# A change to a kernel

A Trainium2 kernel in raw Bass. Each change is traced through the code before it is run; then its result is given, and at the end why.

## The inputs

From the reference program:

~~~python
kernel_name = 'mk_adj_preln_d2_adj_r2_b6dfd7'
~~~

The reference program's inputs, by name, type and shape:

~~~text
x: float32 [32, 256, 128]
adj: float32 [32, 256, 256]
nodemask: float32 [32, 256]
L0_gnn_weight: float32 [5, 128, 128]
L0_gnn_w_ih: float32 [384, 128]
L0_gnn_w_hh: float32 [384, 128]
L0_gnn_b_ih: float32 [384]
L0_gnn_b_hh: float32 [384]
L1_gnn_weight: float32 [128, 128]
L1_gnn_bias: float32 [128]
~~~

## The kernel

This version passes the check below.

~~~python
import concourse.bass as bass
from concourse import mybir
from contextlib import ExitStack
def build(nc, x, adj, nodemask, w_msg, w_ih, w_hh, b_ih, b_hh, w_conv, b_conv, out):
    F32 = mybir.dt.float32
    F32R = mybir.dt.float32r
    ALU = mybir.AluOpType
    ACT = mybir.ActivationFunctionType
    AX = mybir.AxisListType
    B, N, D = x.shape
    L = w_msg.shape[0]
    P = 128
    K = N // P
    GB = 2
    T = GB * K
    COLS = T * P
    CH = 4
    ROUNDS = B // (GB * CH)
    STEPS = L * CH
    LAST = (L - 1) * CH
    ALL = STEPS * ROUNDS
    EPS = 1e-5
    NQ = 3
    x_v = x.rearrange("b n d -> (b n) d").rearrange("(g t p) d -> g p t d", t=T, p=P)
    out_v = out.rearrange("b n d -> (b n) d").rearrange("(g t p) d -> g p t d", t=T, p=P)
    adj_v = adj.rearrange("b n j -> (b n) j").rearrange("(g t p) j -> g p t j", t=T, p=P)
    ctx = ExitStack()
    with ctx:
        def sb(name, shape, dt=F32):
            return ctx.enter_context(nc.sbuf_tensor(name, shape, dt))
        def per_chain(name, shape, dt=F32, n=CH):
            return [sb(f"{name}{i}", shape, dt) for i in range(n)]
        def bank(name):
            return ctx.enter_context(nc.psum_tensor(name, [P, COLS], F32))
        def sem(name):
            return ctx.enter_context(nc.semaphore(name))
        ident = sb("ident", [P, P])
        minus_half = sb("minus_half", [P, 2 * T])
        eps = sb("eps", [P, 2 * T])
        w_conv_f = sb("w_conv_f", [P, P])
        n_mask_rows = B * K
        small_rows = sb("small_rows", [n_mask_rows + 2 * NQ, P])
        small_cols = sb("small_cols", [P, n_mask_rows + 2 * NQ])
        mask_cols = small_cols[:, 0:n_mask_rows]
        b_ih_cols = small_cols[:, n_mask_rows:n_mask_rows + NQ]
        b_hh_cols = small_cols[:, n_mask_rows + NQ:n_mask_rows + 2 * NQ]
        b_rz = sb("b_rz", [P, 2])
        b_out = sb("b_out", [P, T, P])
        u_hi = sb("u_hi", [P, L, NQ * P], F32R)
        u_lo = sb("u_lo", [P, L, NQ * P], F32R)
        v_hi = sb("v_hi", [P, NQ * P], F32R)
        v_lo = sb("v_lo", [P, NQ * P], F32R)
        c_hi = sb("c_hi", [P, P], F32R)
        c_lo = sb("c_lo", [P, P], F32R)
        h = per_chain("h", [P, COLS])
        h_hi = per_chain("h_hi", [P, COLS], F32R)
        h_lo = per_chain("h_lo", [P, COLS], F32R)
        h_end_all = sb("h_end_all", [P, CH * COLS])
        h_end = [h_end_all[:, c * COLS:(c + 1) * COLS] for c in range(CH)]
        n_hi = per_chain("n_hi", [P, T, P], F32R)
        n_lo = per_chain("n_lo", [P, T, P], F32R)
        edge = per_chain("edge", [P, T, N], F32R)
        h0 = per_chain("h0", [P, T, P])
        adj_a = per_chain("adj_a", [P, T, N], n=2)
        adj_b = per_chain("adj_b", [P, T, N])
        x2 = per_chain("x2", [P, T, P])
        h2_all = sb("h2_all", [P, 2 * COLS])
        h2 = [h2_all[:, i * COLS:(i + 1) * COLS].rearrange("p (t d) -> p t d", t=T) for i in range(2)]
        h2_hi = per_chain("h2_hi", [P, T, P], F32R)
        h2_lo = per_chain("h2_lo", [P, T, P], F32R)
        at_hi = per_chain("at_hi", [P, GB, K, N], F32R)
        at_lo = per_chain("at_lo", [P, GB, K, N], F32R)
        g_hi, g_lo = ([a[c][:, 0, :, :].rearrange("p k n -> p (k n)") for c in range(CH)] for a in (at_hi, at_lo))
        W3 = NQ * P
        w_ih_rows = h_end_all[:, 0:W3].rearrange("p (q e) -> p q e", q=NQ)
        w_hh_rows = h_end_all[:, W3:2 * W3].rearrange("p (q e) -> p q e", q=NQ)
        w_ih_t = h_end_all[:, 2 * W3:3 * W3]
        w_msg_rows = h_end_all[:, 3 * W3:3 * W3 + L * P].rearrange("p (l e) -> p l e", l=L)
        w_msg_t = h2_all[:, 0:L * P]
        p_hi = per_chain("p_hi", [P, COLS], F32R, n=2)
        p_lo = per_chain("p_lo", [P, COLS], F32R, n=2)
        r_g = per_chain("r_g", [P, COLS], n=2)
        z_g = per_chain("z_g", [P, COLS], n=2)
        cand = per_chain("cand", [P, COLS], n=2)
        zh = per_chain("zh", [P, COLS], n=2)
        st1 = per_chain("st1", [P, T, 6])
        st2 = per_chain("st2", [P, T, 6])
        mv1 = per_chain("mv1", [P, 2, T])
        mv2 = per_chain("mv2", [P, 3, T])
        spare = sb("spare", [P, 1])
        inv1 = per_chain("inv1", [P, T])
        inv2 = per_chain("inv2", [P, 2 * T])
        ps_hn = [bank("ps_hn0"), bank("ps_hn1")]
        ps_r, ps_z, ps_in, ps_p, ps_t, ps_x = (bank(n) for n in ("ps_r", "ps_z", "ps_in", "ps_p", "ps_t", "ps_x"))
        in_x1 = [sem(f"in_x1_{c}") for c in range(CH)]
        in_a1 = [sem(f"in_a1_{c}") for c in range(CH)]
        in_x2 = [sem(f"in_x2_{c}") for c in range(CH)]
        in_a2 = [sem(f"in_a2_{c}") for c in range(CH)]
        stored = [sem(f"stored_{c}") for c in range(CH)]
        in_w, in_msg, in_small, in_bias = sem("in_w"), sem("in_msg"), sem("in_small"), sem("in_bias")
        t_ready, p_ready, r_ready, z_ready, gates_ready = (
            sem(n) for n in ("t_ready", "p_ready", "r_ready", "z_ready", "gates_ready"))
        hend_t, adj_t, g_ready, y_ready = (sem(n) for n in ("hend_t", "adj_t", "g_ready", "y_ready"))
        t_hi, p_split_hi, r_done, z_done, n_done = (
            sem(n) for n in ("t_hi", "p_split_hi", "r_done", "z_done", "n_done"))
        h_hi_done = sem("h_hi_done")
        n_hi_first = sem("n_hi_first")
        h2_hi_done, at_hi_done, g_hi_done, y_done = (
            sem(n) for n in ("h2_hi_done", "at_hi_done", "g_hi_done", "y_done"))
        t_lo, p_split_lo, rhn_done, cand_done, zn_done, h_done = (
            sem(n) for n in ("t_lo", "p_split_lo", "rhn_done", "cand_done", "zn_done", "h_done"))
        st1_done, mv1_done, ln1_done, h0_done, edge_done = (
            sem(n) for n in ("st1_done", "mv1_done", "ln1_done", "h0_done", "edge_done"))
        adj_summed = sem("adj_summed")
        x2_done, st2_done, mv2_done, ln2_done, h2_done, at_lo_done, g_lo_done = (
            sem(n) for n in ("x2_done", "st2_done", "mv2_done", "ln2_done", "h2_done", "at_lo_done", "g_lo_done"))
        zh_done = sem("zh_done")
        h_lo_done = sem("h_lo_done")
        h_first, n_lo_first, ve1_done, inv1_done, ve2_done, inv2_done, x3_done, h2_lo_done, out_done = (
            sem(n) for n in ("h_first", "n_lo_first", "ve1_done", "inv1_done", "ve2_done", "inv2_done",
                             "x3_done", "h2_lo_done", "out_done"))
        ident0, ident_done, const_done = sem("ident0"), sem("ident_done"), sem("const_done")
        wt_ready, wt_act, wt_dve, u_ready, u_hi_done, u_lo_done = (
            sem(n) for n in ("wt_ready", "wt_act", "wt_dve", "u_ready", "u_hi_done", "u_lo_done"))
        SECOND = ([("h", c, 0) for c in range(CH)] + [("a", c, b) for c in range(CH) for b in range(GB)]
                  + [("g", 0, 0), ("g", 1, 0), ("y", 0, 0), ("g", 2, 0), ("y", 1, 0), ("g", 3, 0), ("y", 2, 0),
                     ("y", 3, 0)])
        assert len(SECOND) == STEPS
        SUM_ADJ, NORM2_STATS, NORM2, SPLIT_H2, ADD_BIAS = 0, 4, 7, 8, 11
        NORM1_STATS, NORM1, EDGES = 11, 14, 16
        class Round:
            def __init__(self, eng, r, first=None, last=None):
                self.eng, self.r = eng, r
                self.least, self.most = (r, r) if first is None else (first, last)
                self.base, self.counts, self.seen = {}, {}, {}
            def step(self, k):
                return 0 <= self.least * STEPS + k and self.most * STEPS + k < ALL
            def group(self, d):
                return 0 <= self.least + d and self.most + d < ROUNDS
            def value(self, per_round, count):
                if isinstance(self.r, int):
                    return self.r * per_round + count
                if not self.least * per_round + count > 0: import traceback; print("ZERO", per_round, count, traceback.extract_stack()[-3].lineno)
                if per_round not in self.base:
                    self.base[per_round] = self.eng.snap(self.r * per_round)
                key = per_round, count
                if key not in self.counts:
                    self.counts = {key: self.eng.snap(self.base[per_round] + count)}
                return self.counts[key]
            def wait(self, s, per_round, count):
                if self.most * per_round + count > 0 and count > self.seen.get(id(s), (s, count - 1))[1]:
                    self.seen[id(s)] = s, count
                    self.eng.wait_ge(s, self.value(per_round, count))
        def rounds(eng, body):
            body(Round(eng, -1))
            body(Round(eng, 0))
            with eng.Fori(1, ROUNDS - 1) as r:
                body(Round(eng, r, 1, ROUNDS - 2))
            body(Round(eng, ROUNDS - 1))
            body(Round(eng, ROUNDS))
        block = ctx.enter_context(nc.Block())
        @block.sync
        def _(sp):
            sp.dma_start(small_rows[0:n_mask_rows, :],
                         nodemask.rearrange("b (k p) -> (b k) p", p=P)).then_inc(in_small, 16)
            sp.dma_start(small_rows[n_mask_rows:n_mask_rows + NQ, :],
                         b_ih.rearrange("(q p) -> q p", p=P)).then_inc(in_small, 16)
            sp.dma_start(small_rows[n_mask_rows + NQ:n_mask_rows + 2 * NQ, :],
                         b_hh.rearrange("(q p) -> q p", p=P)).then_inc(in_small, 16)
            sp.dma_start(w_ih_rows, w_ih.rearrange("(q p) e -> p q e", p=P)).then_inc(in_w, 16)
            sp.dma_start(w_hh_rows, w_hh.rearrange("(q p) e -> p q e", p=P)).then_inc(in_w, 16)
            sp.dma_start(w_msg_rows, w_msg.rearrange("l d e -> d l e")).then_inc(in_msg, 16)
            def body(q):
                r = q.r
                if q.group(+1):
                    for c in range(CH):
                        q.wait(h_first, CH, c + 1)
                        sp.dma_start(h0[c][:], x_v[(r + 1) * CH + c]).then_inc(in_x1[c], 16)
                    for c in range(2):
                        q.wait(edge_done, CH, CH + c - 1)
                        sp.dma_start(adj_a[c][:], adj_v[(r + 1) * CH + c]).then_inc(in_a1[c], 16)
                if q.least == -1:
                    sp.dma_start(w_conv_f[:], w_conv).then_inc(in_bias, 16)
                    for t in range(T):
                        sp.dma_start(b_out[:, t, :],
                                     b_conv.rearrange("(o d) -> o d", o=1).broadcast_to((P, P))).then_inc(in_bias, 16)
                if q.group(0):
                    for c in range(CH):
                        q.wait(at_lo_done, GB * CH, -GB * CH + GB * (c + 1))
                        sp.dma_start(adj_b[c][:], adj_v[r * CH + c]).then_inc(in_a2[c], 16)
                if q.group(+1):
                    for c in range(2, CH):
                        q.wait(edge_done, CH, CH + c - 1)
                        sp.dma_start(adj_a[c - 2][:], adj_v[(r + 1) * CH + c]).then_inc(in_a1[c], 16)
                for c in range(CH + 1):
                    if q.group(-1) and c < CH:
                        q.wait(out_done, CH, -CH + c + 1)
                        sp.dma_start(out_v[(r - 1) * CH + c], x2[c][:]).then_inc(stored[c], 16)
                    if q.group(0) and c > 0:
                        q.wait(stored[c - 1], 16, 0)
                        sp.dma_start(x2[c - 1][:], x_v[r * CH + c - 1]).then_inc(in_x2[c - 1], 16)
            rounds(sp, body)
            for c in range(CH):
                sp.wait_ge(stored[c], 16 * ROUNDS)
        @block.tensor
        def _(pe):
            pe.wait_ge(ident_done, 1)
            pe.wait_ge(in_w, 32)
            for i in range(NQ):
                nc.tensor.transpose(ps_r[:, i * P:(i + 1) * P], w_ih_rows[:, i, :], ident[:])
            for i in range(NQ):
                last = nc.tensor.transpose(ps_z[:, i * P:(i + 1) * P], w_hh_rows[:, i, :], ident[:])
            last.then_inc(wt_ready, 1)
            pe.wait_ge(in_msg, 16)
            for l in range(L):
                ps = ps_in if l < 4 else ps_p
                last = nc.tensor.transpose(ps[:, l % 4 * P:(l % 4 + 1) * P], w_msg_rows[:, l, :], ident[:])
            last.then_inc(wt_ready, 1)
            pe.wait_ge(in_small, 48)
            n = n_mask_rows + 2 * NQ
            nc.tensor.transpose(ps_t[:, 0:n], small_rows[:], ident[0:n, 0:n]).then_inc(wt_ready, 1)
            pe.wait_ge(wt_act, 2)
            pe.wait_ge(wt_dve, 1)
            for l in range(L):
                if l >= 2:
                    pe.wait_ge(u_lo_done, l - 1)
                nc.tensor.matmul(ps_hn[l % 2][:, 0:NQ * P], w_msg_t[:, l * P:(l + 1) * P], w_ih_t,
                                 start=True, stop=True).then_inc(u_ready, 1)
            def mm3(o, w_hi, w_lo, m_hi, m_lo, start, stop):
                nc.tensor.matmul(o, w_hi, m_hi, start=start, stop=False)
                nc.tensor.matmul(o, w_hi, m_lo, start=False, stop=False)
                return nc.tensor.matmul(o, w_lo, m_hi, start=False, stop=stop)
            def gate_h(o, i, c, stop):
                w = slice(i * P, (i + 1) * P)
                return mm3(o[:], v_hi[:, w], v_lo[:, w], h_hi[c][:], h_lo[c][:], True, stop)
            def gate_m(o, i, l, k, start):
                w = slice(i * P, (i + 1) * P)
                return mm3(o[:], u_hi[:, l, w], u_lo[:, l, w], p_hi[k % 2][:], p_lo[k % 2][:], start, True)
            def hn_and_r(q, k):
                l, c = k // CH, k % CH
                if l:
                    q.wait(h_hi_done, LAST, k - CH + 1)
                    q.wait(h_lo_done, LAST, k - CH + 1)
                else:
                    q.wait(t_hi, STEPS, k + 1)
                    q.wait(t_lo, STEPS, k + 1)
                q.wait(rhn_done, STEPS, k - 1)
                gate_h(ps_hn[k % 2], 2, c, True)
                q.wait(r_done, STEPS, k)
                gate_h(ps_r, 0, c, False)
                q.wait(p_split_hi, STEPS, k + 1)
                q.wait(p_split_lo, STEPS, k + 1)
                gate_m(ps_r, 0, l, k, False).then_inc(r_ready, 1)
            def z_and_in(q, k):
                l, c = k // CH, k % CH
                q.wait(z_done, STEPS, k)
                gate_h(ps_z, 1, c, False)
                gate_m(ps_z, 1, l, k, False).then_inc(z_ready, 1)
                q.wait(cand_done, STEPS, k)
                gate_m(ps_in, 2, l, k, True).then_inc(gates_ready, 1)
            def aggregate(q, k):
                c = k % CH
                if k % STEPS < CH:
                    e = k // STEPS * CH + c + 1
                    q.wait(n_hi_first, CH, e)
                    q.wait(n_lo_first, CH, e)
                    q.wait(edge_done, CH, e)
                else:
                    q.wait(t_hi, STEPS, k + 1)
                    q.wait(t_lo, STEPS, k + 1)
                q.wait(p_split_hi, STEPS, k)
                q.wait(p_split_lo, STEPS, k)
                for b in range(GB):
                    for i in range(K):
                        t = b * K + i
                        o = ps_p[:, b * N:(b + 1) * N]
                        nc.tensor.matmul(o, n_hi[c][:, t, :], edge[c][:, t, :], start=(i == 0), stop=False)
                        last = nc.tensor.matmul(o, n_lo[c][:, t, :], edge[c][:, t, :],
                                                start=False, stop=(i == K - 1))
                last.then_inc(p_ready, 1)
            def transposes(q, k):
                c = k % CH
                if k % STEPS < CH:
                    q.wait(h0_done, CH, k // STEPS * CH + c + 1)
                else:
                    q.wait(h_done, STEPS, k - CH + 1)
                q.wait(t_hi, STEPS, k)
                q.wait(t_lo, STEPS, k)
                for t in range(T):
                    src = h0[c][:, t, :] if k % STEPS < CH else h[c][:, t * P:(t + 1) * P]
                    last = nc.tensor.transpose(ps_t[:, t * P:(t + 1) * P], src, ident[:])
                last.then_inc(t_ready, 1)
            def bank_x_read(q, k):
                kind, c, b = SECOND[k]
                if kind == "h":
                    q.wait(x2_done, CH, -CH + c + 1)
                elif kind == "a":
                    q.wait(at_hi_done, GB * CH, -GB * CH + GB * c + b + 1)
                    q.wait(at_lo_done, GB * CH, -GB * CH + GB * c + b + 1)
                elif kind == "g":
                    q.wait(g_hi_done, CH, -CH + c + 1)
                    q.wait(g_lo_done, CH, -CH + c + 1)
                else:
                    q.wait(y_done, CH, -CH + c + 1)
            def second_conv(q, k):
                kind, c, b = SECOND[k]
                if k:
                    bank_x_read(q, k - 1)
                else:
                    q.wait(y_done, CH, -CH)
                if kind == "h":
                    q.wait(h_done, STEPS, -CH + c + 1)
                    for t in range(T):
                        last = nc.tensor.transpose(ps_x[:, t * P:(t + 1) * P],
                                                   h_end[c][:, t * P:(t + 1) * P], ident[:])
                    last.then_inc(hend_t, 1)
                elif kind == "a":
                    q.wait(in_a2[c], 16, 0)
                    for i in range(K):
                        for n in range(K):
                            last = nc.tensor.transpose(
                                ps_x[:, i * N + n * P:i * N + (n + 1) * P],
                                adj_b[c][:, b * K + n, i * P:(i + 1) * P], ident[:])
                    last.then_inc(adj_t, 1)
                elif kind == "g":
                    q.wait(h2_hi_done, CH, -CH + c + 1)
                    q.wait(h2_lo_done, CH, -CH + c + 1)
                    for b in range(GB):
                        for i in range(K):
                            last = mm3(ps_x[:, b * N:(b + 1) * N],
                                       h2_hi[c][:, b * K + i, :], h2_lo[c][:, b * K + i, :],
                                       at_hi[c][:, b, i, :], at_lo[c][:, b, i, :], i == 0, i == K - 1)
                    last.then_inc(g_ready, 1)
                else:
                    q.wait(g_hi_done, CH, -CH + c + 1)
                    q.wait(g_lo_done, CH, -CH + c + 1)
                    for t in range(T):
                        w = slice(t * P, (t + 1) * P)
                        last = mm3(ps_x[:, w], g_hi[c][:, w], g_lo[c][:, w], c_hi[:], c_lo[:], True, True)
                    last.then_inc(y_ready, 1)
            pe.wait_ge(u_hi_done, L)
            pe.wait_ge(u_lo_done, L)
            pe.wait_ge(wt_act, 3)
            pe.wait_ge(wt_dve, 5)
            def body(q):
                for k in range(STEPS):
                    if q.step(k):
                        hn_and_r(q, k)
                    if q.step(k + 1):
                        aggregate(q, k + 1)
                    if q.step(k):
                        z_and_in(q, k)
                    if q.group(-1):
                        second_conv(q, k)
                    if q.step(k + 2):
                        transposes(q, k + 2)
            rounds(pe, body)
        @block.scalar
        def _(act):
            act.wait_ge(wt_ready, 1)
            nc.scalar.activation(v_hi[:], ps_z[:, 0:NQ * P], ACT.Copy).then_inc(wt_act, 1)
            act.wait_ge(wt_ready, 2)
            nc.scalar.activation(w_msg_t[:, 0:COLS], ps_in[:], ACT.Copy)
            nc.scalar.activation(w_msg_t[:, COLS:L * P], ps_p[:, 0:L * P - COLS], ACT.Copy).then_inc(wt_act, 1)
            for l in range(L):
                act.wait_ge(u_ready, l + 1)
                nc.scalar.activation(u_hi[:, l, :], ps_hn[l % 2][:, 0:NQ * P], ACT.Copy).then_inc(u_hi_done, 1)
            act.wait_ge(in_bias, 16 * (1 + T))
            nc.scalar.activation(c_hi[:], w_conv_f[:], ACT.Copy).then_inc(wt_act, 1)
            act.wait_ge(wt_dve, 4)
            def hi(dst, src):
                return nc.scalar.activation(dst, src, ACT.Copy)
            def leave_bank_x(q, k):
                kind, c, b = SECOND[k]
                if kind == "a":
                    q.wait(adj_t, GB * CH, -GB * CH + GB * c + b + 1)
                    hi(at_hi[c][:, b, :, :].rearrange("p k n -> p (k n)"), ps_x[:]).then_inc(at_hi_done, 1)
                elif kind == "g":
                    q.wait(g_ready, CH, -CH + c + 1)
                    hi(g_hi[c], ps_x[:]).then_inc(g_hi_done, 1)
                elif kind == "y":
                    q.wait(y_ready, CH, -CH + c + 1)
                    q.wait(h2_lo_done, CH, 0)
                    if c >= 2:
                        q.wait(out_done, CH, -CH + c - 1)
                    for t in range(T):
                        last = nc.scalar.activation(h2[c % 2][:, t, :], ps_x[:, t * P:(t + 1) * P], ACT.Copy,
                                                    scale=inv2[c][:, T + t:T + t + 1])
                    last.then_inc(y_done, 1)
            def body(q):
                for k in range(STEPS):
                    c_next = (k + 1) % CH
                    if q.step(k + 1):
                        q.wait(t_ready, STEPS, k + 2)
                        if (k + 1) % STEPS < CH:
                            q.wait(gates_ready, STEPS, k + 2 - CH)
                            hi(h_hi[c_next][:], ps_t[:]).then_inc(t_hi, 1)
                        else:
                            q.wait(p_ready, STEPS, k + 2 - CH)
                            hi(n_hi[c_next][:].rearrange("p t d -> p (t d)"), ps_t[:]).then_inc(t_hi, 1)
                    if q.step(k - 1):
                        q.wait(cand_done, STEPS, k)
                        nc.scalar.activation(cand[(k - 1) % 2][:], cand[(k - 1) % 2][:], ACT.Tanh,
                                             bias=b_ih_cols[:, 2:3]).then_inc(n_done, 1)
                    if q.step(k):
                        q.wait(r_ready, STEPS, k + 1)
                        q.wait(rhn_done, STEPS, k - 1)
                        nc.scalar.activation(r_g[k % 2][:], ps_r[:], ACT.Sigmoid,
                                             bias=b_rz[:, 0:1]).then_inc(r_done, 1)
                    if q.step(k - 1) and (k - 1) % STEPS < LAST:
                        q.wait(h_done, STEPS, k)
                        q.wait(gates_ready, STEPS, k)
                        hi(h_hi[(k - 1) % CH][:], h[(k - 1) % CH][:]).then_inc(h_hi_done, 1)
                    if q.step(k + 2) and (k + 2) % STEPS < CH:
                        c = (k + 2) % CH
                        q.wait(h0_done, CH, (k + 2) // STEPS * CH + c + 1)
                        q.wait(p_ready, STEPS, k + 3 - CH)
                        hi(n_hi[c][:], h0[c][:]).then_inc(n_hi_first, 1)
                    if q.step(k + 1):
                        q.wait(p_ready, STEPS, k + 2)
                        q.wait(gates_ready, STEPS, k)
                        hi(p_hi[(k + 1) % 2][:], ps_p[:]).then_inc(p_split_hi, 1)
                    if q.group(-1):
                        if 0 <= k - SPLIT_H2 < CH:
                            c = k - SPLIT_H2
                            q.wait(h2_done, CH, -CH + c + 1)
                            hi(h2_hi[c][:], h2[c % 2]).then_inc(h2_hi_done, 1)
                        if k:
                            leave_bank_x(q, k - 1)
                    if q.step(k):
                        q.wait(z_ready, STEPS, k + 1)
                        q.wait(zn_done, STEPS, k - 1)
                        q.wait(zh_done, STEPS, k - 1)
                        nc.scalar.activation(z_g[k % 2][:], ps_z[:], ACT.Sigmoid,
                                             bias=b_rz[:, 1:2]).then_inc(z_done, 1)
                if q.group(-1):
                    leave_bank_x(q, STEPS - 1)
            rounds(act, body)
        @block.vector
        def _(dve):
            dve.wait_ge(wt_ready, 1)
            nc.vector.tensor_copy(w_ih_t, ps_r[:, 0:NQ * P]).then_inc(wt_dve, 1)
            dve.wait_ge(wt_act, 1)
            nc.vector.tensor_tensor(v_lo[:], ps_z[:, 0:NQ * P], v_hi[:].bitcast(F32),
                                    ALU.subtract).then_inc(wt_dve, 1)
            dve.wait_ge(wt_ready, 3)
            nc.vector.tensor_copy(small_cols[:], ps_t[:, 0:n_mask_rows + 2 * NQ]).then_inc(wt_dve, 1)
            dve.wait_ge(wt_dve, 3)
            nc.vector.tensor_tensor(b_rz[:], b_ih_cols[:, 0:2], b_hh_cols[:, 0:2], ALU.add).then_inc(wt_dve, 1)
            for l in range(L):
                dve.wait_ge(u_hi_done, l + 1)
                nc.vector.tensor_tensor(u_lo[:, l, :], ps_hn[l % 2][:, 0:NQ * P], u_hi[:, l, :].bitcast(F32),
                                        ALU.subtract).then_inc(u_lo_done, 1)
            dve.wait_ge(wt_act, 3)
            nc.vector.tensor_tensor(c_lo[:], w_conv_f[:], c_hi[:].bitcast(F32), ALU.subtract).then_inc(wt_dve, 1)
            def lo(dst, src, part):
                return nc.vector.tensor_tensor(dst, src, part.bitcast(F32), ALU.subtract)
            def statistics(q, src, st, mv, st_done, mv_done, count):
                for t in range(T):
                    last = nc.vector.bn_stats(st[:, t, :], src[:, t, :])
                last.then_inc(st_done, 1)
                q.wait(st_done, CH, count)
                nc.vector.memset(spare[:], 0.0)
                for t in range(T):
                    last = nc.vector.bn_aggr(mv[:, 0:2, t], st[:, t, :])
                last.then_inc(mv_done, 1)
            def leave_bank_x(q, k):
                kind, c, b = SECOND[k]
                if kind == "h":
                    q.wait(hend_t, CH, -CH + c + 1)
                    q.wait(in_x2[c], 16, 0)
                    for t in range(T):
                        col = ((q.r - 1) * CH + c) * T + t
                        last = nc.vector.scalar_tensor_tensor(
                            x2[c][:, t, :], ps_x[:, t * P:(t + 1) * P], mask_cols[:, bass.ds(col, 1)],
                            x2[c][:, t, :], ALU.mult, ALU.add)
                    last.then_inc(x2_done, 1)
                elif kind == "a":
                    q.wait(at_hi_done, GB * CH, -GB * CH + GB * c + b + 1)
                    lo(at_lo[c][:, b, :, :].rearrange("p k n -> p (k n)"), ps_x[:],
                       at_hi[c][:, b, :, :].rearrange("p k n -> p (k n)")).then_inc(at_lo_done, 1)
                elif kind == "g":
                    q.wait(g_hi_done, CH, -CH + c + 1)
                    lo(g_lo[c], ps_x[:], g_hi[c]).then_inc(g_lo_done, 1)
            def before_work(q, k):
                if k:
                    leave_bank_x(q, k - 1)
                if 0 <= k - SUM_ADJ < CH:
                    c = k - SUM_ADJ
                    q.wait(in_a2[c], 16, 0)
                    nc.vector.reduce_sum(mv2[c][:, 2, :], adj_b[c][:], AX.X).then_inc(adj_summed, 1)
                if 0 <= k - NORM2_STATS < CH:
                    c = k - NORM2_STATS
                    q.wait(x2_done, CH, -CH + c + 1)
                    statistics(q, x2[c], st2[c], mv2[c], st2_done, mv2_done, -CH + c + 1)
                if 0 <= k - NORM2 < CH:
                    c = k - NORM2
                    q.wait(inv2_done, CH, -CH + c + 1)
                    if c < 2:
                        q.wait(out_done, CH, -CH)
                    else:
                        q.wait(h2_lo_done, CH, -CH + c - 1)
                    for t in range(T):
                        last = nc.vector.tensor_scalar(h2[c % 2][:, t, :], x2[c][:, t, :], mv2[c][:, 0, t:t + 1],
                                                       inv2[c][:, t:t + 1], ALU.subtract, ALU.mult)
                    last.then_inc(ln2_done, 1)
                    q.wait(ln2_done, CH, -CH + c + 1)
                    for t in range(T):
                        last = nc.vector.tensor_scalar(h2[c % 2][:, t, :], h2[c % 2][:, t, :], 0.0,
                                                       inv2[c][:, T + t:T + t + 1], ALU.max, ALU.mult)
                    last.then_inc(h2_done, 1)
            def after_work(q, k):
                if 0 <= k - NORM1_STATS < CH:
                    c = k - NORM1_STATS
                    q.wait(in_x1[c], 16, 32)
                    statistics(q, h0[c], st1[c], mv1[c], st1_done, mv1_done, CH + c + 1)
                if 0 <= k - NORM1 < CH:
                    c = k - NORM1
                    q.wait(inv1_done, CH, CH + c + 1)
                    for t in range(T):
                        last = nc.vector.tensor_scalar(h0[c][:, t, :], h0[c][:, t, :], mv1[c][:, 0, t:t + 1],
                                                       inv1[c][:, t:t + 1], ALU.subtract, ALU.mult)
                    last.then_inc(ln1_done, 1)
                    q.wait(ln1_done, CH, CH + c + 1)
                    nc.vector.tensor_scalar(h0[c][:], h0[c][:], 0.0, None, ALU.max).then_inc(h0_done, 1)
                if 0 <= k - EDGES < CH:
                    c = k - EDGES
                    q.wait(in_a1[c], 16, 32)
                    q.wait(p_ready, STEPS, LAST + c + 1)
                    nc.vector.tensor_scalar(edge[c][:], adj_a[c % 2][:], 0.0, None,
                                            ALU.not_equal).then_inc(edge_done, 1)
            def body(q):
                for k in range(STEPS):
                    c_next, c_last = (k + 1) % CH, (k - 1) % CH
                    if q.step(k + 1):
                        q.wait(t_hi, STEPS, k + 2)
                        if (k + 1) % STEPS < CH:
                            lo(h_lo[c_next][:], ps_t[:], h_hi[c_next][:]).then_inc(t_lo, 1)
                        else:
                            lo(n_lo[c_next][:].rearrange("p t d -> p (t d)"), ps_t[:],
                               n_hi[c_next][:].rearrange("p t d -> p (t d)")).then_inc(t_lo, 1)
                    if q.step(k - 1):
                        i = (k - 1) % 2
                        q.wait(n_done, STEPS, k)
                        nc.vector.scalar_tensor_tensor(cand[i][:], z_g[i][:], 1.0, cand[i][:],
                                                       ALU.subtract, ALU.mult).then_inc(zn_done, 1)
                        q.wait(zn_done, STEPS, k)
                        q.wait(zh_done, STEPS, k)
                        dst = h[c_last] if (k - 1) % STEPS < LAST else h_end[c_last]
                        nc.vector.tensor_tensor(dst[:], zh[i][:], cand[i][:], ALU.subtract).then_inc(h_done, 1)
                    if q.step(k):
                        q.wait(r_done, STEPS, k + 1)
                        nc.vector.scalar_tensor_tensor(cand[k % 2][:], ps_hn[k % 2][:], b_hh_cols[:, 2:3],
                                                       r_g[k % 2][:], ALU.add, ALU.mult).then_inc(rhn_done, 1)
                    if q.step(k + 1):
                        q.wait(p_split_hi, STEPS, k + 2)
                        lo(p_lo[(k + 1) % 2][:], ps_p[:], p_hi[(k + 1) % 2][:]).then_inc(p_split_lo, 1)
                    if q.group(-1):
                        before_work(q, k)
                    if q.group(+1):
                        after_work(q, k)
                    if q.step(k):
                        q.wait(gates_ready, STEPS, k + 1)
                        q.wait(rhn_done, STEPS, k + 1)
                        nc.vector.tensor_tensor(cand[k % 2][:], ps_in[:], cand[k % 2][:],
                                                ALU.add).then_inc(cand_done, 1)
                if q.group(-1):
                    leave_bank_x(q, STEPS - 1)
            rounds(dve, body)
        @block.gpsimd
        def _(pool):
            nc.gpsimd.memset(ident[:], 0.0).then_inc(ident0, 1)
            nc.gpsimd.memset(minus_half[:], -0.5).then_inc(const_done, 1)
            nc.gpsimd.memset(eps[:], EPS).then_inc(const_done, 1)
            pool.wait_ge(ident0, 1)
            nc.gpsimd.affine_select(out=ident[:], in_=ident[:], compare_op=ALU.not_equal, fill=1.0, base=0,
                                    pattern=[[-1, P]], channel_multiplier=1).then_inc(ident_done, 1)
            pool.wait_ge(const_done, 2)
            def inverse_roots(q, dst, src, added, done, count):
                nc.gpsimd.tensor_tensor(dst, src, eps[:, 0:dst.shape[1]], ALU.add).then_inc(added, 1)
                q.wait(added, CH, count)
                nc.gpsimd.tensor_tensor(dst, dst, minus_half[:, 0:dst.shape[1]], ALU.pow).then_inc(done, 1)
            def store_ready(q, k):
                kind, c, b = SECOND[k]
                if kind == "y":
                    q.wait(y_done, CH, -CH + c + 1)
                    q.wait(x3_done, CH, -CH + c + 1)
                    nc.gpsimd.tensor_tensor(x2[c][:], x2[c][:], h2[c % 2], ALU.add).then_inc(out_done, 1)
            def body(q):
                for k in range(STEPS):
                    c_next, c_last = (k + 1) % CH, (k - 1) % CH
                    if q.step(k + 1) and (k + 1) % STEPS < CH:
                        q.wait(t_lo, STEPS, k + 2)
                        nc.gpsimd.tensor_tensor(h[c_next][:], h_hi[c_next][:].bitcast(F32),
                                                h_lo[c_next][:].bitcast(F32), ALU.add).then_inc(h_first, 1)
                    if q.step(k - 1) and (k - 1) % STEPS < LAST:
                        q.wait(h_hi_done, LAST, k)
                        nc.gpsimd.tensor_tensor(h_lo[c_last][:], h[c_last][:], h_hi[c_last][:].bitcast(F32),
                                                ALU.subtract).then_inc(h_lo_done, 1)
                    if q.step(k + 2) and (k + 2) % STEPS < CH:
                        c = (k + 2) % CH
                        q.wait(n_hi_first, CH, (k + 2) // STEPS * CH + c + 1)
                        nc.gpsimd.tensor_tensor(n_lo[c][:], h0[c][:], n_hi[c][:].bitcast(F32),
                                                ALU.subtract).then_inc(n_lo_first, 1)
                    if q.group(-1):
                        if 0 <= k - NORM2_STATS < CH:
                            c = k - NORM2_STATS
                            q.wait(adj_summed, CH, -CH + c + 1)
                            q.wait(mv2_done, CH, -CH + c + 1)
                            inverse_roots(q, inv2[c][:], mv2[c][:, 1:3, :].rearrange("p s t -> p (s t)"),
                                          ve2_done, inv2_done, -CH + c + 1)
                        if 0 <= k - SPLIT_H2 < CH:
                            c = k - SPLIT_H2
                            q.wait(h2_hi_done, CH, -CH + c + 1)
                            nc.gpsimd.tensor_tensor(h2_lo[c][:], h2[c % 2], h2_hi[c][:].bitcast(F32),
                                                    ALU.subtract).then_inc(h2_lo_done, 1)
                        if 0 <= k - ADD_BIAS < CH:
                            c = k - ADD_BIAS
                            q.wait(ln2_done, CH, -CH + c + 1)
                            nc.gpsimd.tensor_tensor(x2[c][:], x2[c][:], b_out[:], ALU.add).then_inc(x3_done, 1)
                        if k:
                            store_ready(q, k - 1)
                    if q.group(+1) and 0 <= k - NORM1_STATS < CH:
                        c = k - NORM1_STATS
                        q.wait(mv1_done, CH, CH + c + 1)
                        inverse_roots(q, inv1[c][:], mv1[c][:, 1, :], ve1_done, inv1_done, CH + c + 1)
                    if q.step(k):
                        q.wait(z_done, STEPS, k + 1)
                        if k < CH:
                            q.wait(h_first, CH, k + 1)
                        nc.gpsimd.tensor_tensor(zh[k % 2][:], z_g[k % 2][:], h[k % CH][:],
                                                ALU.mult).then_inc(zh_done, 1)
                if q.group(-1):
                    store_ready(q, STEPS - 1)
            rounds(pool, body)
_INS = ["x", "adj", "nodemask", "L0_gnn_weight", "L0_gnn_w_ih", "L0_gnn_w_hh", "L0_gnn_b_ih", "L0_gnn_b_hh",
        "L1_gnn_weight", "L1_gnn_bias"]
def kernel(**inputs):
    import numpy as _np
    import concourse.bacc as _bacc
    from concourse import mybir as _mybir
    from concourse.bass_utils import run_bass_kernel_spmd as _run
    nc = _bacc.Bacc("TRN2", target_bir_lowering=False, num_devices=1)
    arrays, args = {}, []
    for name in _INS:
        a = _np.ascontiguousarray(inputs[name])
        arrays[f"in_{name}"] = a
        args.append(nc.dram_tensor(f"in_{name}", a.shape, _mybir.dt.from_np(a.dtype), kind="ExternalInput").ap())
    shape = inputs["x"].shape
    out = nc.dram_tensor("out", shape, _mybir.dt.from_np(_np.dtype("float32")), kind="ExternalOutput").ap()
    build(nc, *args, out)
    return _run(nc, [arrays], core_ids=[0]).results[0]["out"]
~~~

## The check

Each version is built for the chip and then run in the instruction-level simulator with its race detector on. The run must end, and the outputs must be finite and agree with the reference within bounds. A version can fail by a data race, a semaphore race, a deadlock, NaN or inf, wrong values, a read of memory that it has not written, or a refusal by the build. The simulator fills memory that was never written with NaN and refuses most reads of bytes that still belong to an earlier tile.

## Change 1, to the kernel above

~~~diff
--- before.py
+++ after.py
@@ -140,7 +140,7 @@
             def value(self, per_round, count):
                 if isinstance(self.r, int):
                     return self.r * per_round + count
-                if not self.least * per_round + count > 0: import traceback; print("ZERO", per_round, count, traceback.extract_stack()[-3].lineno)
+                assert self.least * per_round + count > 0, (per_round, count)
                 if per_round not in self.base:
                     self.base[per_round] = self.eng.snap(self.r * per_round)
                 key = per_round, count
@@ -307,7 +307,7 @@
                 if k:
                     bank_x_read(q, k - 1)
                 else:
-                    q.wait(y_done, CH, -CH)
+                    q.wait(t_hi, STEPS, 2)
                 if kind == "h":
                     q.wait(h_done, STEPS, -CH + c + 1)
                     for t in range(T):
@@ -496,9 +496,7 @@
                 if 0 <= k - NORM2 < CH:
                     c = k - NORM2
                     q.wait(inv2_done, CH, -CH + c + 1)
-                    if c < 2:
-                        q.wait(out_done, CH, -CH)
-                    else:
+                    if c >= 2:
                         q.wait(h2_lo_done, CH, -CH + c - 1)
                     for t in range(T):
                         last = nc.vector.tensor_scalar(h2[c % 2][:, t, :], x2[c][:, t, :], mv2[c][:, 0, t:t + 1],
~~~

### Trace

1. The hunks in order.
 - Hunk 1, in `Round.value`: the debug `print` becomes `assert self.least * per_round + count > 0`. It runs at build time, only for the `Fori` round, where `least` is 1.
 - Hunk 2, in `second_conv` on the tensor engine at k = 0: `q.wait(y_done, CH, -CH)` becomes `q.wait(t_hi, STEPS, 2)`. It guards PSUM bank `ps_x`.
 - Hunk 3, in `before_work` on the vector engine (NORM2): the wait on `out_done` (CH, -CH) for c < 2 goes, and the `h2_lo_done` wait stays for c >= 2. It guards `h2[0]` and `h2[1]`.

2. Constants. `assert len(SECOND) == STEPS` gives 4 + 8 + 8 = 20, so STEPS = 20, CH = 4, L = 5, LAST = 16. ALL = 20 * ROUNDS.

3. Can the assert fire? With least = 1 the value is per_round + count, so count must exceed -per_round. Smallest remaining counts:
 - `-CH + c + 1` gives 1 at c = 0.
 - `-GB * CH + GB * (c + 1)` gives 8 - 6 = 2.
 - `-CH + c - 1` occurs only for c >= 2, giving 1.
 - `rhn_done` with k - 1 = -1 gives 19; `p_ready` and `gates_ready` with k + 2 - CH = -2 give 18.
 - `stored` and `in_a2` with 0 give 16; `h_hi_done` has k - CH + 1 >= 1.
 The only two that reached 0 were the waits with count -CH, and both are removed. The assert stays silent.

4. Hunk 3: what orders the overwrite of `h2[0]` now? The last reader in the previous pass is gpsimd, `tensor_tensor(x2[c][:], x2[c][:], h2[c % 2], ALU.add).then_inc(out_done, 1)`, for c = 2 and c = 3. The c = 3 one comes from `store_ready(q, STEPS - 1)` at the end of the previous body. In the new body gpsimd issues `inverse_roots` at k = 4 and later, incrementing `inv2_done`. NORM2 at k = 7 still does `q.wait(inv2_done, CH, -CH + c + 1)`. The Trainium skill calls GPSIMD per-Q7 strict FIFO, and an instruction completes only when all eight cores are done. Each core therefore finished its read of `h2` before its share of the later root. The inner `q.wait(added, CH, count)` sits behind the same queue. That line closes the reuse.

5. Hunk 2 in a middle round r. The previous use of `ps_x` ends with ACT's y activations for c = 3 in `leave_bank_x(q, STEPS - 1)`. ACT's next body begins at k = 0 with `hi(h_hi[c_next][:], ps_t[:]).then_inc(t_hi, 1)`, which brings `t_hi` to 20r + 2, after those reads in ACT's strict FIFO. Reaching it needs `t_ready` at 20r + 2, made by `transposes(q, 21)` in the previous body at k = 19, and `gates_ready` at 20r - 2, also earlier. So no cycle in a middle round, and the bank reuse is ordered.

6. Does `seen` drop the new wait? In round r at k = 0, `hn_and_r` waits `t_hi` with count 1; 2 > 1, so the new wait is emitted. `aggregate(q, 1)` takes its k < CH branch and does not touch `t_hi`.

7. The first rounds: Round -1 and Round 0 have `group(-1)` false, so nothing is emitted there. Round 1, the first pass of the loop, waits for 22, which step 21 supplies.

8. The last round, `body(Round(eng, ROUNDS))`. `q.group(-1)` tests 0 <= ROUNDS - 1 < ROUNDS: true, so `second_conv(q, 0)` runs. `q.step(0)` tests ROUNDS * 20 < ALL: false, so no tensor-engine step work precedes it and `seen` is empty. The wait is emitted with the integer `self.r * per_round + count` = 20 * ROUNDS + 2 = ALL + 2.

9. How high does `t_hi` go? ACT increments it only under `if q.step(k + 1)`, once in either branch. Round -1 gives one (k = 19, step 0). Each later round gives the next 20, except that Round ROUNDS - 1 stops at k = 18, since at k = 19 the step number equals ALL. Round ROUNDS gives none. The total is exactly ALL. With ROUNDS = 4 it ends at 80 while the wait asks for 82.

10. Does anything else raise `t_hi`? Preamble instructions use `wt_act`, `u_hi_done` and others, never `t_hi`. The tensor engine therefore stops at the first `second_conv` of the last round. `hend_t` stays short, so DVE's `q.wait(hend_t, CH, -CH + c + 1)` blocks, then `out_done`, and the sync engine's final stores wait for ever.

11. Weighing: the assert and the removed `out_done` wait hold up. The replacement wait is sound in the middle rounds but unreachable in the final drain round, on every schedule. The forecast is a hang at the end of the run.

Verdict before the run: it deadlocks (chance of passing: 3 in 100).

### Result

The version deadlocked.

~~~text
DeadlockException: Deadlock detected!
simulate(): machine quiescent with 19 timeline(s) still parked — deadlock:
  core 0 I-299: parked on SemWait { wait: SyncWait { sync_type: semaphore, id: 173, ant_name: Some("out_done"), wait_mode: sem_ge_imm, wait_value: Some(13), wait_reg: None }, receive_overhead_ns: 0 }
  core 0 I-3321: parked on SemWait { wait: SyncWait { sync_type: semaphore, id: 133, ant_name: Some("t_hi"), wait_mode: sem_ge_imm, wait_value: Some(82), wait_reg: None }, receive_overhead_ns: 12 }
  core 0 I-4686: parked on SemWait { wait: SyncWait { sync_type: semaphore, id: 130, ant_name: Some("adj_t"), wait_mode: sem_ge_imm, wait_value: Some(25), wait_reg: None }, receive_overhead_ns: 8 }
[cut]
~~~

## Trying a fix

Steps 8 to 10 found this fault: the message parks I-3321 on `t_hi` at 82, their ALL + 2 with a total of 80. `out_done` at 13 and `adj_t` at 25 are last-round waits downstream. That round needs a reachable wait that still covers the `ps_x` reads.

~~~diff
--- before.py
+++ after.py
@@ -307,6 +307,8 @@
                 if k:
                     bank_x_read(q, k - 1)
+                elif q.step(1):
+                    q.wait(t_hi, STEPS, 2)
                 else:
-                    q.wait(t_hi, STEPS, 2)
+                    q.wait(y_done, CH, -CH)
                 if kind == "h":
                     q.wait(h_done, STEPS, -CH + c + 1)
~~~

`q.step(1)` is the condition under which ACT makes the awaited `t_hi` increment at k = 0. It is false only in the last round, where `y_done` is awaited at 12, the count of the three earlier groups. That value is an integer, so the assert is not reached. The remaining risk is the race detector's view of hunk 3, which relies on GPSIMD queue order, and of the `t_hi` wait, which relies on ACT's. The deadlock hid the end of the run. Chance of passing: 88 in 100.

The patched version passed the check.

The run confirms that the end is reached and values agree; it was not run on a chip. The patch cures the fault and gives up only the new `t_hi` wait in the last round. "It is false only in the last round" is wrong: `q.step(1)` also fails in Round -1, where `group(-1)` keeps `second_conv` out. Hunk 3 passed only together with the others, so no run tested it alone.

## Why change 1 failed

A wait is satisfiable only if the increments already made, together with those still to come that do not depend on it, can reach its value. ACT counts `t_hi` under `if q.step(k + 1)`, while `second_conv` runs under `q.group(-1)`, which outlives it by one round. The passing kernel waited for `y_done` with count -CH, and the y steps of the earlier rounds supply that. On a chip the wait is just as unreachable, so a hang is likely (not run): the Trainium skill's page on debugging hangs names unsatisfiable semaphore waits as a cause.

The trace in hindsight. The forecast was right. Steps 8 and 9 decided it, and both hold; the message bears out the ROUNDS = 4 that step 9 supposed.

One detail of step 3 is false, without effect on the verdict: `p_ready` is never waited on with k + 2 - CH = -2, since that branch is first taken at k = 3. Its smallest count is k + 3 - CH = -1, which gives 19, so the assert still stays silent.

The result settles that the assert of step 3 did not stop the build. The patched version leaves the `out_done` wait of step 4 out and passes, which supports the `inv2_done` argument in the simulator only. It also passes with the `t_hi` wait in the middle rounds, as step 5 argued. Step 10's DVE park on `hend_t` is not in the printed part of the message.

To carry over. When a wait in a software-pipelined kernel is moved to a different semaphore, count that semaphore's increments for the drain round as well: a stage that still runs there may wait on a producer whose guard has already stopped it.
